# A change to a kernel

A Trainium2 kernel in raw Bass. Each change is traced through the code before it is run; then its result is given, and at the end why.

## The inputs

From the reference program:

~~~python
kernel_name = 'mk_decoder_preln_d1_seqx_r4_6cbac6'
~~~

The reference program's inputs, by name, type and shape:

~~~text
x: float32 [4, 512, 256]
ctx_1024: float32 [4, 1601, 256]
mask_BxSxS2_bk1: bool [4, 512, 1601]
L0_attn_W_in: float32 [1024, 256]
L0_attn_W_conv: float32 [512, 1, 4]
L0_attn_b_conv: float32 [512]
L0_attn_W_x: float32 [32, 512]
L0_attn_W_dt: float32 [512, 512]
L0_attn_b_dt: float32 [512]
L0_attn_W_out: float32 [256, 512]
L0_attn_A_log: float32 [512, 16]
L0_attn_D: float32 [512]
L0_xattn_Wq: float32 [256, 256]
L0_xattn_bq: float32 [256]
L0_xattn_Wk: float32 [256, 256]
L0_xattn_bk: float32 [256]
L0_xattn_Wv: float32 [256, 256]
L0_xattn_bv: float32 [256]
L0_xattn_Wo: float32 [256, 256]
L0_xattn_bo: float32 [256]
L0_ffn_Wg: float32 [8, 256]
L0_ffn_W1: float32 [8, 704, 256]
L0_ffn_W2: float32 [8, 704, 256]
L0_ffn_W3: float32 [8, 256, 704]
~~~

## The kernel

This version passes the check below. Parts that the changes do not touch are left out, as marked.

~~~python
from contextlib import ExitStack
import concourse.bass as bass
from concourse import mybir
F32 = mybir.dt.float32
F32R = mybir.dt.float32r
I32 = mybir.dt.int32
U32 = mybir.dt.uint32
U8 = mybir.dt.uint8
ACT = mybir.ActivationFunctionType
ALU = mybir.AluOpType
AX_X = mybir.AxisListType.X
P = 128
EPS = 1e-5
MASKED = -1000000000.0
NEG_HUGE = -3.0e38
def at(i, n=1):
    return bass.ds(i, n)
def wait(eng, sem, value):
    if isinstance(value, int) and value <= 0:
        return
    eng.wait_ge(sem, value)
def decoder_kernel(nc, io, dims):
    B, S, D, S2, DI, NST, TAPS, E, HF = dims
    KD = D // P
    KI = DI // P
    T = S // P
    G = B * T
    KC = -(-S2 // P)
    S2_LAST = S2 - (KC - 1) * P
    CH = -(-S2 // 4)
    CHUNKS = [(c * CH, min(S2, (c + 1) * CH)) for c in range(4)]
    KH = -(-HF // P)
    H_LAST = HF - (KH - 1) * P
    HH = HF // 2
    NT = (2 * B * S + E * (P - 1)) // P
    ffn_sorted = nc.dram_tensor("ffn_sorted", [NT * P, D], F32).ap()
    xn3_dram = nc.dram_tensor("xn3_dram", [G * P, D], F32).ap()
    b_dram = nc.dram_tensor("b_dram", [B, NST * S], F32).ap()
    top = ExitStack()
    with top:
        def sem(name):
            return top.enter_context(nc.semaphore(name))
        def buf(ctx, name, shape, dt=F32):
            return ctx.enter_context(nc.sbuf_tensor(name, shape, dt))
# ... lines 45 to 49 left out
STEADY = {
# ... lines 51 to 68 left out
FILL = {
# ... lines 70 to 76 left out
FIRST = {
# ... lines 78 to 83 left out
LAST = {
# ... lines 85 to 98 left out
DRAIN = {
# ... lines 100 to 111 left out
def mixer_phase(nc, io, dims, env, sem, buf):
    B, S, D, S2, DI, NST, TAPS, E, HF = dims
    KD, KI, T, KC = env["KD"], env["KI"], env["T"], env["KC"]
# ... lines 115 to 117 left out
    STEPS = KI * NST
    NPT = -(-KC // 4)
    NAV = -(-KC // 2)
    NB = 4
    HS = 8
    DS = 2
    QCH = len(CHUNKS)
    with ExitStack() as ctx:
        def sb(name, shape, dt=F32):
            return buf(ctx, name, shape, dt)
        def ps(name):
            return ctx.enter_context(nc.psum_tensor(name, [P, 512], F32))
# ... lines 130 to 179 left out
        CONV_BANKS = (pm[1], pm[0], pm[1], pm[0])
        RES_BANKS = (pm[1], pm[0], pm[1], pm[0])
        DT_BANKS = (pm[1], pm[0], pm[0], pm[0])
        xn_m = sim[:, 1, 0:T * D].rearrange("p (t d) -> p t d", t=T)
        XN = (xn_m, xn, xn)
# ... lines 185 to 198 left out
        LN = [{k: sem(f"ln{i}_{k}") for k in ("stat", "mv", "var", "log", "r0", "newton", "xn", "tr", "xT")}
              for i in range(3)]
        XNT = (xnT_m, xnT_a, xnT_a)
        LN_BANKS = (pm, pa, pa)
        def rows(b, t):
            return x_all[:, b * T + t, :]
        def of_row(t, b, j):
            return t[:, (b % 2) * KI + j, :]
        def ln_statistics(dve, i, b):
            s, (stat, mv, var, log, r, tmp) = LN[i], ln_buf[i]
            for t in range(T):
                nc.vector.bn_stats(stat[:, t, :], rows(b, t)).then_inc(s["stat"], 1)
            dve.wait_ge(s["stat"], b * T + T)
            for t in range(T):
                nc.vector.bn_aggr(mv[:, t, :], stat[:, t, :]).then_inc(s["mv"], 1)
            dve.wait_ge(s["mv"], b * T + T)
            nc.vector.tensor_scalar(var[:], mv[:, :, 1], EPS, None, ALU.add).then_inc(s["var"], 1)
        def ln_root(act, i, b):
            s, (stat, mv, var, log, r, tmp) = LN[i], ln_buf[i]
            act.wait_ge(s["var"], b + 1)
            nc.scalar.activation(log[:], var[:], ACT.Ln).then_inc(s["log"], 1)
            act.wait_ge(s["log"], b + 1)
            nc.scalar.activation(r[:], log[:], ACT.Exp, scale=-0.5).then_inc(s["r0"], 1)
# ... lines 222 to 235 left out
        def ln_transpose(pe, i, b, k):
            for t in range(T):
                pe.wait_ge(LN[i]["xn"], b * T + t + 1)
                last = nc.tensor.transpose(LN_BANKS[i][k][:, t * P:(t + 1) * P], XN[i][:, t, k * P:(k + 1) * P], ident[:])
            last.then_inc(LN[i]["tr"], 1)
        def ln_evacuate(act, i, b):
            for k in range(KD):
                act.wait_ge(LN[i]["tr"], b * KD + k + 1)
                nc.scalar.copy(XNT[i][:, k, :], LN_BANKS[i][k][:]).then_inc(LN[i]["xT"], 1)
        with nc.Block() as block:
            @block.sync
            def _(sp):
# ... lines 248 to 265 left out
                def context(b):
                    wait(sp, av_mm, b * T)
                    wait(sp, s_mm, b * QCH * T)
                    wait(sp, ctx_ld, b * 48)
                    full = (KC - 1) * P
                    sp.dma_start(ctx_t[:], io["ctxT"][b].rearrange("(k p) s -> p k s", p=P)).then_inc(ctx_ld, 16)
                    sp.dma_start(ctx_n[:, 0:KC - 1, :], io["ctx"][b, 0:full, :].rearrange(
                        "(c p) d -> p c d", p=P)).then_inc(ctx_ld, 16)
                    sp.dma_start(ctx_n[0:S2_LAST, KC - 1, :], io["ctx"][b, full:S2, :]).then_inc(ctx_ld, 16)
                def load_mask(b, q):
                    wait(sp, pick_ok, b * QCH * T + QCH * (q - 1))
                    wait(sp, mask_ld, 16 * (b * T + q))
                    sp.dma_start(mask[:, q % 2, 0:S2], io["mask"][b, q * P:(q + 1) * P, :]).then_inc(mask_ld, 16)
                def store_b(b):
                    sp.wait_ge(b_ev, b + 1)
                    sp.dma_start(b_dram[b].rearrange("(n s) -> n s", n=NST), b_row).then_inc(b_st, 16)
                def load_b(b, c):
                    sp.wait_ge(b_st, 16 * (b + 1))
                    n = NST // NB
                    wait(sp, u_ok, b * STEPS - NST + n * (c + 1))
                    wait(sp, b_ld, 16 * (b * NB + c))
                    sp.dma_start(b_all[:, c * n:(c + 1) * n, :], b_dram[at(b), c * n * S:(c + 1) * n * S].to_broadcast(
                        (P, n * S)).rearrange("p (n s) -> p n s", n=n)).then_inc(b_ld, 16)
                def store_tokens(b):
                    for t in range(T):
                        sp.wait_ge(LN[2]["xn"], b * T + t + 1)
                        sp.dma_start(xn3_dram[at(b * S + t * P, P), :], xn[:, t, :]).then_inc(tok_st, 16)
                store_b(0)
                for c in range(NB):
# ... lines 295 to 321 left out
            def _(pool):
# ... lines 323 to 336 left out
                def times_x(b, j):
                    pool.wait_ge(dt_ok, b * KI + j + 1)
                    wait(pool, yg_ok, b * KI + j - 1)
                    nc.gpsimd.tensor_tensor(dtx[:, j % 2, :], dt_[:, j % 2, :], of_row(xs, b, j), ALU.mult).then_inc(dtx_ok, 1)
                def body(b, scan, inp, att_, when):
                    a, m = b - 1, b + 1
                    for i in range(STEPS):
                        j, n = divmod(i, NST)
                        if scan:
                            if j == 0 and n % (NST // NB) == 0:
                                pool.wait_ge(b_ld, 16 * (b * NB + n // (NST // NB) + 1))
                            if n == 0:
                                pool.wait_ge(dtx_ok, b * KI + j + 1)
                            wait(pool, scan_ok, b * STEPS + i - 1)
                            nc.gpsimd.tensor_tensor(u[:, i % 2, :], dtx[:, j % 2, :], b_all[:, n, :],
                                                    ALU.mult).then_inc(u_ok, 1)
# ... lines 353 to 381 left out
            def _(act):
                def exp_and_ln():
                    nc.scalar.preload_act_table_set("natural_log_exp_and_others")
                exp_and_ln()
                def softplus(b, j):
                    act.wait_ge(dt_mm, b * KI + j + 1)
                    wait(act, dt_ok, b * KI + j)
                    if j == 0:
                        act.wait_ge(b_st, 16 * (b + 1))
                    z, e, n = DT_BANKS[j], dt_[:, j % 2, :], 3 * (b * KI + j)
                    nc.scalar.activation(e, z[:], ACT.Abs, bias=b_dt[:, j:j + 1]).then_inc(sp_step, 1)
                    nc.scalar.activation(sp_pos[:], z[:], ACT.Relu, bias=b_dt[:, j:j + 1]).then_inc(pos_ok, 1)
                    act.wait_ge(sp_step, n + 1)
                    nc.scalar.activation(e, e, ACT.Exp, scale=-1.0).then_inc(sp_step, 1)
                    act.wait_ge(sp_step, n + 2)
                    nc.scalar.activation(e, e, ACT.Ln, bias=1.0).then_inc(sp_step, 1)
                def copy_sums(b, j):
                    act.wait_ge(sum_ok, b * STEPS + NST * (j + 1))
                    nc.scalar.copy(dtx[:, j % 2, :], ysum[:]).then_inc(yT_ok, 1)
                def silus(m):
                    act.wait_ge(conv_step, (TAPS - 1) * (m * KI + KI))
                    for j in range(KI):
                        nc.scalar.activation(of_row(xs, m, j), of_row(xs, m, j), ACT.Silu).then_inc(silu_ok, 1)
                    act.wait_ge(res_ev, m * KI + KI)
                    for j in range(KI):
                        nc.scalar.activation(of_row(gate, m, j), of_row(gate, m, j), ACT.Silu).then_inc(res_ok, 1)
                    exp_and_ln()
                def body(b, scan, inp, att_, when):
                    a, m = b - 1, b + 1
                    exp_and_ln()
                    for i in range(STEPS):
                        j, n = divmod(i, NST)
                        if scan:
                            if i == 0 and not att_:
                                act.wait_ge(a_ok, 1)
                            if n == 0:
                                act.wait_ge(dt_ok, b * KI + j + 1)
                            wait(act, scan_ok, b * STEPS + i - DS + 1)
                            nc.scalar.activation(da[i % DS][:], dt_[:, j % 2, :], ACT.Exp,
                                                 scale=a_neg[:, j, n:n + 1]).then_inc(da_ok, 1)
# ... lines 422 to 504 left out
            def _(dve):
                def set_up_biases():
                    dve.wait_ge(ones_ok, 1)
                    dve.wait_ge(wa_ld, 16 * 9)
                    for k in range(KD):
                        nc.vector.tensor_scalar(bk_b[:, k, :], ones, b_qkv[:, 1, k:k + 1], None, ALU.mult).then_inc(bias_b, 1)
                        nc.vector.tensor_scalar(bv_b[:, k, :], ones, b_qkv[:, 2, k:k + 1], None, ALU.mult).then_inc(bias_b, 1)
                def set_up_products():
                    dve.wait_ge(setup_mm, 1)
                    flat = "p k d -> p (k d)"
                    nc.vector.tensor_copy(w_qk[:].rearrange(flat), pa[0][:, 0:KD * D]).then_inc(setup_ok, 1)
                    nc.vector.tensor_copy(w_vo[:].rearrange(flat), pa[1][:, 0:KD * D]).then_inc(setup_ok, 1)
                    nc.vector.tensor_copy(c_vo[:], pv[:, 0:D]).then_inc(setup_ok, 1)
                    nc.vector.tensor_copy(wq_bk[:], pv[:, D:D + KD]).then_inc(setup_ok, 1)
                    nc.vector.tensor_copy(bq_k[:], pv[:, D + KD:D + 2 * KD]).then_inc(setup_ok, 1)
                    nc.vector.tensor_scalar(neg_c0[:], pv[:, D + 2 * KD:D + 2 * KD + 1], -1.0, MASKED, ALU.mult,
                                            ALU.add).then_inc(setup_ok, 1)
                    dve.wait_ge(setup_ok, 6)
                def convolve(m, j):
                    x_ps, n = CONV_BANKS[j], (TAPS - 1) * (m * KI + j)
                    if isinstance(m, int) and m == 0:
                        dve.wait_ge(wi_ld, 48)
                    dve.wait_ge(tap_ok, m * KI + j + 1)
                    for s in range(1, TAPS):
                        if s > 1:
                            dve.wait_ge(conv_step, n + s - 1)
                        tail = of_row(xs, m, j)[:, s:S]
                        nc.vector.scalar_tensor_tensor(
                            out=tail, in0=x_ps[:, 0:S - s], scalar=w_conv[:, j, TAPS - 1 - s:TAPS - s],
                            in1=tail, op0=ALU.mult, op1=ALU.add).then_inc(conv_step, 1)
                def add_softplus(b, j):
                    dve.wait_ge(pos_ok, b * KI + j + 1)
                    dve.wait_ge(sp_step, 3 * (b * KI + j + 1))
                    nc.vector.tensor_tensor(dt_[:, j % 2, :], sp_pos[:], dt_[:, j % 2, :], ALU.add).then_inc(dt_ok, 1)
                def read_out(b, j):
                    dve.wait_ge(back_mm, b * KI + j + 1)
                    nc.vector.scalar_tensor_tensor(out=dtx[:, j % 2, :], in0=of_row(xs, b, j), scalar=d_skip[:, j:j + 1],
                                                   in1=ysum[:], op0=ALU.mult, op1=ALU.add).then_inc(y_ok, 1)
                    dve.wait_ge(y_ok, b * KI + j + 1)
                    if isinstance(b, int) and b == 0 and j == 0:
                        dve.wait_ge(res_st, 16)
                        dve.wait_ge(res_st, 16)
                    dve.wait_ge(res_ok, b * KI + j + 1)
                    nc.vector.tensor_tensor(yg[:, j, :], dtx[:, j % 2, :], of_row(gate, b, j), ALU.mult).then_inc(yg_ok, 1)
                def pick(a, q, c):
                    lo, hi = CHUNKS[c]
                    if c == 0:
                        dve.wait_ge(inv_ok, a * T + q + 1)
                    dve.wait_ge(s_mm, a * QCH * T + QCH * q + c + 1)
                    nc.vector.copy_predicated(sim[:, q % 2, lo:hi], mask[:, q % 2, lo:hi], pa[c % 2][:, 0:hi - lo]).then_inc(pick_ok, 1)
                def maximum(a, q):
                    dve.wait_ge(pick_ok, a * QCH * T + QCH * (q + 1))
                    nc.vector.reduce_max(row_max[:, q:q + 1], sim[:, q % 2, :], AX_X).then_inc(max_ok, 1)
                    dve.wait_ge(max_ok, a * T + q + 1)
                    nc.vector.tensor_scalar(row_max[:, q:q + 1], row_max[:, q:q + 1], -1.0, None,
                                            ALU.mult).then_inc(nmax_ok, 1)
                def body(b, scan, inp, att_, when):
                    a, m = b - 1, b + 1
                    for i in range(STEPS):
                        j, n = divmod(i, NST)
                        if scan:
                            dve.wait_ge(da_ok, b * STEPS + i + 1)
                            dve.wait_ge(u_ok, b * STEPS + i + 1)
                            wait(dve, sum_ok, b * STEPS + i - HS + 1)
                            if not att_ and i == HS - 4:
                                set_up_products()
# ... lines 571 to 606 left out
                        if att_:
# ... lines 608 to 610 left out
                            if i == when["ln_a_norm"]:
                                wait(dve, tok_st, 16 * T * a)
                                ln_normalise(dve, 1, a)
                            if i == when["row_const"]:
# ... lines 615 to 648 left out
            def _(pe):
# ... lines 650 to 670 left out
                def keep_warm(count, bank):
                    for _ in range(count):
                        nc.tensor.transpose(bank[:, 0:P], ident[:], ident[:])
                def project_in(m, j, k, bank, done):
                    last = nc.tensor.matmul(bank[:], w_in[:, k, j * P:(j + 1) * P], xnT_m[:, k, :],
                                            start=k == 0, stop=k == KD - 1)
                    if k == KD - 1:
                        last.then_inc(done, 1)
                def project_dt(b, j, k):
                    last = nc.tensor.matmul(DT_BANKS[j][:], w_dt[:, k, j * P:(j + 1) * P], of_row(xs, b, k),
                                            start=k == 0, stop=k == KI - 1)
                    if k == KI - 1:
                        last.then_inc(dt_mm, 1)
                def sum_state(b, i):
                    if i % NST == 0:
                        wait(pe, y_ok, b * KI + i // NST)
                    pe.wait_ge(scan_ok, b * STEPS + i + 1)
                    n = i % NST
                    for t in range(T):
                        last = nc.tensor.matmul(ysum[:, t * P:(t + 1) * P], h[:, i % HS, t * P:(t + 1) * P], ident[:],
                                                is_transpose=True, start=n == 0 and t == 0, stop=n == NST - 1 and t == T - 1)
                    last.then_inc(sum_ok, 1)
                def turn_sums(b, j):
                    pe.wait_ge(yT_ok, b * KI + j + 1)
                    for t in range(T):
                        last = nc.tensor.transpose(ysum[:, t * P:(t + 1) * P], dtx[:, j % 2, t * P:(t + 1) * P], ident[:])
                    last.then_inc(back_mm, 1)
                def sum_states(b, i, scan, att_, when):
                    def summed(n):
                        return max(0, min(2 * (n - when["y_turn"] - 1), n))
# ... lines 701 to 712 left out
                def mamba_in(b, i, scan, att_, when):
# ... lines 714 to 723 left out
                    for j in range(KI):
                        for k in range(KD):
                            if i == when["in_proj"][j][k]:
# ... lines 727 to 730 left out
                                elif j == 1 and k == 0 and scan:
                                    pe.wait_ge(pos_ok, b * KI + 2)
                                elif j >= 2 and k == 0:
                                    pe.wait_ge(conv_step, (TAPS - 1) * (m * KI + j - 1))
                                project_in(m, j, k, CONV_BANKS[j], ip_mm)
                    for j in range(KI):
                        for k in range(KD):
                            if i == when["res_proj"][j][k]:
                                if k == 0 and j == 0:
                                    pe.wait_ge(conv_step, (TAPS - 1) * (m * KI + 3))
                                elif k == 0 and j == 1 and scan:
                                    pe.wait_ge(pos_ok, b * KI + 3)
                                elif k == 0 and j == 1:
                                    pe.wait_ge(conv_step, (TAPS - 1) * (m * KI + 4))
                                elif k == 0:
                                    pe.wait_ge(res_ev, m * KI + j - 1)
                                project_in(m, KI + j, k, RES_BANKS[j], res_mm)
# ... lines 748 to 765 left out
                def mamba_rest(b, i, inp, att_, when):
                    for k in range(KI):
                        if i == when["dt_proj"][1][k]:
                            if k == 0 and inp:
                                pe.wait_ge(LN[0]["xT"], (b + 1) * KD + 1)
                            elif k == 0:
                                pe.wait_ge(pos_ok, b * KI)
                            project_dt(b, 1, k)
                        if i == when["dt_proj"][2][k]:
                            if k == 0 and inp:
                                pe.wait_ge(conv_step, (TAPS - 1) * ((b + 1) * KI + 4))
                            elif k == 0:
                                pe.wait_ge(pos_ok, b * KI + 2)
                            project_dt(b, 2, k)
                        if i == when["dt_proj"][3][k]:
                            if k == 0 and inp:
                                pe.wait_ge(res_ev, (b + 1) * KI + 4)
                            elif k == 0:
                                pe.wait_ge(pos_ok, b * KI + 3)
                            project_dt(b, 3, k)
                def attention(a, i, scan, inp, when):
                    b = a + 1
                    for t in range(T):
                        if i == when["out_proj"][t]:
                            if t == 0:
                                pe.wait_ge(yg_ok, a * KI + KI)
                                wait(pe, LN[2]["xT"], a * KD)
                            for j in range(KI):
                                last = nc.tensor.matmul(pa[t // 2][:, t % 2 * D:t % 2 * D + D], yg[:, j, t * P:(t + 1) * P],
# ... lines 795 to 801 left out
                    if i == when["query_const"]:
                        pe.wait_ge(LN[1]["xT"], a * KD + KD)
                        wait(pe, r_ok, a)
                        for t in range(T):
                            for k in range(KD):
# ... lines 807 to 816 left out
                    for q in range(T):
                        for c in range(QCH):
                            if i == when["score"][q][c]:
                                lo, hi = CHUNKS[c]
                                if q == 0 and c == 0:
                                    pe.wait_ge(q_ok, a * KD + KD)
                                    pe.wait_ge(ctx_ld, 48 * (a + 1))
                                if c >= 2:
                                    pe.wait_ge(pick_ok, QCH * (a * T + q) + c - 1)
                                elif q == 1:
                                    pe.wait_ge(pick_ok, QCH * a * T + c + 3)
                                elif q >= 2:
                                    pe.wait_ge(pt_ok, NPT * (a * T + q - 2) + c + 3)
                                for k in range(KD):
                                    last = nc.tensor.matmul(pa[c % 2][:, 0:hi - lo], xnT_a[:, k, q * P:(q + 1) * P],
                                                            ctx_t[:, k, lo:hi], start=k == 0, stop=k == KD - 1)
                                last.then_inc(s_mm, 1)
                        for g in range(NPT):
                            if i == when["p_turn"][q][g]:
                                if g == 0:
                                    pe.wait_ge(exp_ok, a * T + q + 1)
                                if g >= 2:
                                    pe.wait_ge(pt_ok, NPT * (a * T + q) + g - 1)
                                elif q < T - 1:
                                    pe.wait_ge(pick_ok, QCH * (a * T + q + 1) + g + 3)
                                else:
                                    pe.wait_ge(pt_ok, NPT * (a * T + q - 1) + g + 3)
                                for c in range(4 * g, min(4 * g + 4, KC)):
                                    w = P if c < KC - 1 else S2_LAST
                                    last = nc.tensor.transpose(pa[g % 2][0:w, (c - 4 * g) * P:(c - 4 * g + 1) * P],
                                                               sim[:, q % 2, c * P:c * P + w], ident[:])
                                last.then_inc(pt_mm, 1)
                        for g in range(NAV):
                            if i == when["av"][q][g]:
                                if q > 0 and g == 0:
                                    pe.wait_ge(x2_ok, a * T + q)
                                elif g == 0:
                                    pe.wait_ge(c_ok, a + 1)
                                pe.wait_ge(pt_ok, NPT * (a * T + q) + g // 2 + 1)
                                for c in range(2 * g, min(2 * g + 2, KC)):
                                    w = P if c < KC - 1 else S2_LAST
                                    for k in range(KD):
                                        last = nc.tensor.matmul(pv[:, k * P:(k + 1) * P], ctx_n[0:w, c, k * P:(k + 1) * P],
# ... lines 860 to 883 left out
                def body(b, scan, inp, att_, when):
                    for i in range(STEPS):
                        if not scan and not att_ and i == 0:
                            pe.wait_ge(id_ok, 1)
                        keep_warm(when["warm"].get(i, 0), pm[1] if att_ else da[0])
                        if scan or att_ and i < NST:
                            sum_states(b, i, scan, att_, when)
                        if att_:
                            attention(b - 1, i, scan, inp, when)
                        if scan:
                            mamba_rest(b, i, inp, att_, when)
                        if inp:
                            mamba_in(b, i, scan, att_, when)
                body(-1, False, True, False, FILL)
                body(0, True, True, False, FIRST)
                for b in range(1, B - 1):
                    body(b, True, True, True, STEADY)
                body(B - 1, True, False, True, LAST)
                body(B, False, False, True, DRAIN)
def routed_ffn_phase(nc, io, dims, env, sem, buf):
    B, S, D, S2, DI, NST, TAPS, E, HF = dims
    KD, G, KH, H_LAST, HH, NT = (env[k] for k in ("KD", "G", "KH", "H_LAST", "HH", "NT"))
    x_all, ident, scores = env["x_all"], env["ident"], env["scores"]
    ffn_sorted, xn3_dram = env["ffn_sorted"], env["xn3_dram"]
    NGU = KD * HF
    NW = 2 * NGU + KH * D
    PARTS = ((0, 2 * NGU), (2 * NGU, NW))
    COLS = NT + NT % 2
    LOOP = NT + 2
    WLD = 16 * 5
    with ExitStack() as ctx:
        def sb(name, shape, dt=F32):
            return buf(ctx, name, shape, dt)
        w_raw = sb("w_raw", [P, 2, NW])
        w_hi = sb("w_hi", [P, 2 * NW], F32R)
        w_lo = sb("w_lo", [P, 2 * NW], F32R)
        tok_in = sb("tok_in", [P, 2, D])
        tok = sb("tok", [P, NT, D])
        tokT_hi = sb("tokT_hi", [P, 2, KD * P], F32R)
        tokT_lo = sb("tokT_lo", [P, 2, KD * P], F32R)
        act_ = sb("act_", [P, HF])
        hid = sb("hid", [P, 2, KH * P])
        hidT_hi = sb("hidT_hi", [P, KH, P], F32R)
        hidT_lo = sb("hidT_lo", [P, KH, P], F32R)
        y_sb = sb("y_sb", [P, 2, D])
        tri = sb("tri", [P, P])
        ones = sb("ones2", [P, P])
        iot = sb("iot", [P, P], I32)
        iot_f = sb("iot_f", [P, P])
        num = sb("num", [P, G], I32)
        num_f = sb("num_f", [P, G])
# ... lines 935 to 940 left out
        w_top = sb("w_top", [P, 2, G])
        first = sb("first", [P, 2, G])
        w_low = sb("w_low", [P, 2, G])
        w_part = sb("w_part", [P, 2, G])
# ... lines 945 to 948 left out
        both = sb("both", [P, G, E])
# ... lines 950 to 963 left out
        y_two = tok[:, 0:G, :]
        place_row = w_lo[:, NW:NW + 2 * G * P].rearrange("p (k g m) -> p k g m", k=2, g=G)
        place_tile = w_lo[:, 0:2 * G * COLS].rearrange("p (k g t) -> p k g t", k=2, g=G)
        hot_tile = tok[:].rearrange("p i d -> p (i d)")[:, 0:2 * G * COLS].rearrange("p (k g t) -> p k g t", k=2, g=G)
        tile_end = sb("tile_end", [1, E + 4], I32)
        silu_scrap = sb("silu_scrap", [P, 1])
        pool_scrap2 = sb("pool_scrap2", [P, 16])
        def ps(name, n=512):
            return ctx.enter_context(nc.psum_tensor(name, [P, n], F32))
        ps_g = [ps("ps_g0"), ps("ps_g1")]
        ps_u = [ps("ps_u0"), ps("ps_u1")]
        ps_x, ps_h0, ps_h1, ps_y = ps("ps_x"), ps("ps_h0"), ps("ps_h1"), ps("ps_y")
        iota_ok, tri_zero, tri_ok, one_ok = (sem(n) for n in ("iota_ok", "tri_zero", "tri_ok", "one_ok"))
        step, mask_ok, rank_mm, pos_ok2, tab_ok = (sem(n) for n in ("step", "mask_ok", "rank_mm", "pos_ok2", "tab_ok"))
        tile_hot, row_hot, id_mm, id_ok = (sem(n) for n in ("tile_hot", "row_hot", "id_mm", "tok_id_ok"))
        out_st = sem("out_st")
        first_ld, wts_ld = ([sem(f"{n}{p}") for p in range(2)] for n in ("first_ld", "wts_ld"))
        hi_ok, w_ok = sem("hi_ok"), sem("w_ok")
        tile_ld, y_st = ([sem(f"{n}{p}") for p in range(2)] for n in ("tile_ld", "y_st"))
        PAIRS = 4
        tok_ld = [sem(f"tok_ld{n}") for n in range(PAIRS)]
        AHEAD = 4
        def so_far(i, p):
            return i * 8 + 16 - 8 * p
        x_mm, xT_hi, xT_lo, gu_mm, silu2_ok, hid_ok, h_mm, hT_hi, hT_lo, y_mm, y_ok2 = (
            sem(n) for n in ("x_mm", "xT_hi", "xT_lo", "gu_mm", "silu2_ok", "hid_ok", "h_mm", "hT_hi", "hT_lo", "y_mm",
                             "y_ok2"))
        low_ld, up_ld, comb = sem("low_ld"), [sem(f"up_ld{g}") for g in range(G // 2)], sem("comb")
        low_in = sem("low_in")
        def load_expert(eng, e, p, done):
            w, full, last = w_raw[:, p, :], (KH - 1) * P, NW - D
            for n, src in enumerate((io["w1T"], io["w2T"])):
                eng.dma_start(w[:, n * NGU:(n + 1) * NGU].rearrange("p (k h) -> p k h", k=KD),
                              src[at(e)].rearrange("a (k p) h -> p (a k) h", p=P)).then_inc(done, 16)
            eng.dma_start(w[:, 2 * NGU:last].rearrange("p (c d) -> p c d", d=D),
                          io["w3T"][at(e), 0:full, :].rearrange("a (c p) d -> p (a c) d", p=P)).then_inc(done, 16)
            for half in range(2):
                eng.dma_start(w[half * H_LAST:(half + 1) * H_LAST, last:NW],
                              io["w3T"][at(e), full:HF, :].rearrange("a p d -> p (a d)")).then_inc(done, 16)
        def gathered(i):
            return 32 * (i // (2 * PAIRS) + 1) - (16 if i == NT - 1 and NT % 2 else 0)
        def reload(eng, e, p, done):
            eng.wait_ge(w_ok, 2 * e + 2)
            load_expert(eng, e + 2, p, done)
        with nc.Block() as block:
            @block.sync
            def _(sp):
                load_expert(sp, 0, 0, first_ld[0])
                load_expert(sp, 1, 1, first_ld[1])
                def load(i, q):
                    come = gathered(i) if isinstance(i, int) else (i - q) * (16 // PAIRS) + 32
                    sp.wait_ge(tok_ld[q // 2], come)
                    sp.dma_start(tok_in[:, q % 2, :], tok[:, at(i), :].rearrange("p a d -> p (a d)")
                                 ).then_inc(tile_ld[q % 2], 16)
                def store(i, p):
                    sp.wait_ge(y_ok2, i + 1)
                    sp.dma_start(ffn_sorted[at(i * P, P), :], y_sb[:, p, :]).then_inc(y_st[p], 16)
                for e in range(2):
                    reload(sp, e, e, first_ld[e])
                def store_and_load(i, q):
                    store(i, q % 2)
                    load(i + AHEAD, (q + AHEAD) % GROUP)
                GROUP = 2 * PAIRS
                LAST = (NT - AHEAD) // GROUP * GROUP
# ... lines 1028 to 1040 left out
            def _(pool):
# ... lines 1042 to 1051 left out
                def split(e, p):
                    for n, (lo, hi) in enumerate(PARTS):
                        nc.gpsimd.tensor_copy(w_hi[:, p * NW + lo:p * NW + hi], w_raw[:, p, lo:hi]).then_inc(hi_ok, 1)
                        pool.wait_ge(hi_ok, 2 * e + n + 1)
                        take_wait()
                        nc.gpsimd.tensor_tensor(w_lo[:, p * NW + lo:p * NW + hi], w_raw[:, p, lo:hi],
                                                w_hi[:, p * NW + lo:p * NW + hi].bitcast(F32), ALU.subtract).then_inc(w_ok, 1)
                taken = [0]
                def take_wait():
                    k = taken[0] % 16
                    nc.gpsimd.tensor_tensor(pool_scrap2[:, k:k + 1], ident[:, 0:1], ident[:, 0:1], ALU.mult)
                    taken[0] += 1
                def next_expert(e, p, loaded, count):
                    last_tile = pool.value_load(tile_end[0:1, at(e - 2)], min_val=1, max_val=NT)
                    pool.wait_ge(y_mm, last_tile)
                    take_wait()
                    pool.wait_ge(loaded, count)
                    take_wait()
                    split(e, p)
# ... lines 1071 to 1084 left out
                        reload(pool, 2 * j + p, p, wts_ld[p])
                for p in range(2):
                    next_expert(E - 2 + p, p, wts_ld[p], WLD * (E // 2 - 2))
                def fetch(y, k, done):
                    for g in range(G):
                        pool.indirect_dma_start(y[:, g, :], None, ffn_sorted,
                                                bass.IndirectOffsetOnAxis(ap=pos[:, k, g:g + 1], axis=0)).then_inc(done(g), 16)
                def stored(n):
                    for p in range(2):
                        stores = pool.value_load(tile_end[0:1, E + 2 * p + n:E + 2 * p + n + 1], min_val=1, max_val=NT)
                        pool.wait_ge(y_st[p], stores * 16)
                        take_wait()
                pool.wait_ge(pos_ok2, 1)
                stored(0)
                fetch(y_one, 0, lambda g: low_ld)
                stored(1)
                fetch(y_two, 1, lambda g: up_ld[g // 2])
            @block.scalar
            def _(act):
                def round_tokens(i, p):
                    act.wait_ge(x_mm, i + 1)
                    wait(act, gu_mm, 2 * (i - 1))
                    nc.scalar.copy(tokT_hi[:, p, :], ps_x[:, 0:KD * P]).then_inc(xT_hi, 1)
                def silu(i):
                    for c in range(2):
                        act.wait_ge(gu_mm, 2 * i + c + 1)
                        wait(act, hid_ok, 2 * (i - 1) + c + 1)
                        nc.scalar.activation(act_[:, c * HH:(c + 1) * HH], ps_g[c][:, 0:HH], ACT.Silu).then_inc(silu2_ok, 1)
                def round_hidden(i):
                    act.wait_ge(h_mm, 2 * i + 2)
                    wait(act, y_mm, i)
                    nc.scalar.copy(hidT_hi[:, 0:4, :], ps_h0[:].rearrange("p (c m) -> p c m", c=4)).then_inc(hT_hi, 1)
                    nc.scalar.copy(hidT_hi[:, 4:KH, :], ps_h1[:, 0:(KH - 4) * P].rearrange("p (c m) -> p c m", m=P)
                                   ).then_inc(hT_hi, 1)
                for p in range(2):
                    act.wait_ge(first_ld[p], WLD)
                    for lo, hi in PARTS:
                        nc.scalar.copy(w_hi[:, p * NW + lo:p * NW + hi], w_raw[:, p, lo:hi]).then_inc(hi_ok, 1)
                nc.scalar.activation(silu_scrap[:], ident[:, 0:1], ACT.Silu)
                round_tokens(0, 0)
                round_tokens(1, 1)
                silu(0)
                def pair(i):
                    for k in range(2):
                        round_hidden(i + k - 1)
                        round_tokens(i + k + 1, k)
                        silu(i + k)
                pair(1)
                with act.Fori(3, NT - 2, 2) as i:
                    pair(i)
                round_hidden(NT - 3)
                round_tokens(NT - 1, 0)
# ... lines 1137 to 1141 left out
            def _(dve):
                count = [0]
                def chain(ins):
                    ins.then_inc(step, 1)
                    count[0] += 1
                    dve.wait_ge(step, count[0])
                def over_e(t):
                    return t.unsqueeze(2).to_broadcast([P, G, E])
                def over_g(t):
                    return t.unsqueeze(1).to_broadcast([P, G, E])
# ... lines 1152 to 1169 left out
                dve.wait_ge(one_ok, 3)
                chain(nc.vector.tensor_copy(tot[:], ps_u[0][:, 0:G * E].rearrange("p (g e) -> p e g", e=E)))
                flat = "p e g -> p (e g)"
                chain(nc.vector.tensor_tensor_scan(inc[:].rearrange(flat), seg[:].rearrange(flat), tot[:].rearrange(flat),
                                                   0.0, ALU.mult, ALU.add))
                chain(nc.vector.tensor_tensor(tot[:], inc[:], tot[:], ALU.subtract))
                chain(nc.vector.tensor_tensor(slot[:], ps_g[0][:, 0:G * E].rearrange("p (g e) -> p g e", e=E),
                                              tot[:].rearrange("p e g -> p g e"), ALU.add))
                chain(nc.vector.tensor_copy(cnt_f[:], inc[:, :, G - 1]))
# ... lines 1179 to 1186 left out
                for k in range(2):
                    chain(nc.vector.tensor_tensor(eq[:], oh[:, k, :, :], slot[:], ALU.mult))
                    chain(nc.vector.reduce_sum(pos_f[:, k, :], eq[:], AX_X))
                chain(nc.vector.tensor_tensor(first[:, 0, :], pos_f[:, 0, :], pos_f[:, 1, :], ALU.is_lt))
                chain(nc.vector.tensor_scalar(first[:, 1, :], first[:, 0, :], -1.0, 1.0, ALU.mult, ALU.add))
                chain(nc.vector.tensor_tensor(w_part[:, 0, :], pos_f[:, 0, :], pos_f[:, 1, :], ALU.min))
                chain(nc.vector.tensor_tensor(pos_f[:, 1, :], pos_f[:, 0, :], pos_f[:, 1, :], ALU.max))
# ... lines 1194 to 1204 left out
                    nc.vector.tensor_tensor(place_tile[:, k, :, :], hot_tile[:, k],
                                            num_f[:].unsqueeze(2).to_broadcast(hot), ALU.mult).then_inc(tile_hot, 1)
                    for g in range(0, G, G // 2):
                        hot_r = [P, G // 2, P]
                        nc.vector.tensor_tensor(place_row[:, k, g:g + G // 2, :], iot_f[:].unsqueeze(1).to_broadcast(hot_r),
                                                r_f[:, k, g:g + G // 2].unsqueeze(2).to_broadcast(hot_r), ALU.is_equal
                                                ).then_inc(row_hot, 1)
                for k in range(2):
                    chain(nc.vector.tensor_tensor(w_part[:, 0, :], w_top[:, 0, :], first[:, k, :], ALU.mult))
                    chain(nc.vector.tensor_tensor(w_part[:, 1, :], w_top[:, 1, :], first[:, 1 - k, :], ALU.mult))
                    chain(nc.vector.tensor_tensor(w_low[:, k, :], w_part[:, 0, :], w_part[:, 1, :], ALU.add))
                dve.wait_ge(id_mm, 1)
                nc.vector.tensor_copy(tok_id[:], ps_y[:, 0:NT]).then_inc(id_ok, 1)
                shape = [1, LOOP, E]
                chain(nc.vector.tensor_tensor(ge[:], tile_id[:].unsqueeze(2).to_broadcast(shape),
                                              tend[0:1, :].unsqueeze(1).to_broadcast(shape), ALU.is_ge))
                chain(nc.vector.reduce_sum(tile_e[:], ge[:], AX_X))
                chain(nc.vector.tensor_scalar(tile_e[:], tile_e[:], float(E - 1), None, ALU.min))
                chain(nc.vector.tensor_copy(tile_end[:, 0:E], tend[0:1, :]))
                chain(nc.vector.tensor_scalar(tile_end[:, E:E + 2], tend[0:1, E - 2:E], 1.0, None, ALU.add))
                chain(nc.vector.tensor_copy(tile_end[:, E + 2:E + 4], tend[0:1, E - 2:E]))
                chain(nc.vector.tensor_scalar(tile_end[:, E:E + 4], tile_end[:, E:E + 4], 1, None, ALU.arith_shift_right))
                nc.vector.tensor_copy(tile_expert[:], tile_e[:]).then_inc(tab_ok, 1)
                def multiply(i, p):
                    for c in range(2):
                        dve.wait_ge(silu2_ok, 2 * i + c + 1)
                        wait(dve, h_mm, 2 * (i - 1))
                        if c == 1:
                            nc.vector.tensor_tensor(hid[:, p, HF:KH * P], act_[:, HF - H_LAST:HF],
                                                    ps_u[c][:, HH - H_LAST:HH], ALU.mult)
                        nc.vector.tensor_tensor(hid[:, p, c * HH:(c + 1) * HH], act_[:, c * HH:(c + 1) * HH],
                                                ps_u[c][:, 0:HH], ALU.mult).then_inc(hid_ok, 1)
                def rest_of_tokens(i, p):
                    dve.wait_ge(xT_hi, i + 1)
                    wait(dve, gu_mm, 2 * (i - 1))
                    nc.vector.tensor_tensor(tokT_lo[:, p, :], ps_x[:, 0:KD * P], tokT_hi[:, p, :].bitcast(F32),
                                            ALU.subtract).then_inc(xT_lo, 1)
                def rest_of_hidden(i):
                    wait(dve, y_mm, i)
                    dve.wait_ge(hT_hi, 2 * i + 1)
                    for c, n, bank in ((0, 4, ps_h0), (4, KH - 5, ps_h1)):
                        if c:
                            dve.wait_ge(hT_hi, 2 * i + 2)
                        nc.vector.tensor_tensor(hidT_lo[:, c:c + n, :], bank[:, 0:n * P].rearrange("p (c m) -> p c m", m=P),
                                                hidT_hi[:, c:c + n, :].bitcast(F32), ALU.subtract).then_inc(hT_lo, 1)
                    low_half = hidT_hi[H_LAST:P, KH - 1, :]
                    nc.vector.tensor_tensor(low_half, ps_h1[H_LAST:P, (KH - 5) * P:(KH - 4) * P], low_half.bitcast(F32),
                                            ALU.subtract).then_inc(hT_lo, 1)
                def evacuate(i, p):
                    dve.wait_ge(y_mm, i + 1)
                    wait(dve, y_st[p], so_far(i - 2, p))
                    nc.vector.tensor_copy(y_sb[:, p, :], ps_y[:, 0:D]).then_inc(y_ok2, 1)
                def split_rest(e):
                    for n, (lo, hi) in enumerate(PARTS):
                        dve.wait_ge(hi_ok, 2 * e + n + 1)
                        nc.vector.tensor_tensor(w_lo[:, e * NW + lo:e * NW + hi], w_raw[:, e, lo:hi],
                                                w_hi[:, e * NW + lo:e * NW + hi].bitcast(F32), ALU.subtract).then_inc(w_ok, 1)
                split_rest(0)
                rest_of_tokens(0, 0)
# ... lines 1264 to 1266 left out
                def pair(i):
                    for k in range(2):
                        rest_of_hidden(i + k - 1)
                        rest_of_tokens(i + k + 1, k)
                        multiply(i + k, 1 - k)
                        evacuate(i + k - 1, k)
                def add_lower(first, last):
                    dve.wait_ge(low_ld, 16 * G)
                    for g in range(first, last):
                        nc.vector.scalar_tensor_tensor(out=x_all[:, g, :], in0=y_one[:, g, :], scalar=w_low[:, 0, g:g + 1],
                                                       in1=x_all[:, g, :], op0=ALU.mult, op1=ALU.add).then_inc(low_in, 1)
# ... lines 1278 to 1300 left out
            def _(pe):
                def keep_warm(count):
                    for _ in range(count):
                        nc.tensor.transpose(ps_g[1][:, 0:P], ident[:], ident[:])
                keep_warm(36)
                pe.wait_ge(mask_ok, 1)
                pe.wait_ge(tri_ok, 1)
                pe.wait_ge(one_ok, 3)
                flat = "p g e -> p (g e)"
                nc.tensor.matmul(ps_g[0][:, 0:G * E], tri[:], both[:].rearrange(flat), start=True, stop=True)
                nc.tensor.matmul(ps_u[0][:, 0:G * E], ones[:], both[:].rearrange(flat), start=True, stop=True).then_inc(rank_mm, 1)
                keep_warm(55)
                for k in range(2):
                    pe.wait_ge(tile_hot, k + 1)
                    for g in range(G):
                        if g % (G // 2) == 0:
                            pe.wait_ge(row_hot, 2 * k + g // (G // 2) + 1)
                        last = nc.tensor.matmul(ps_y[:, 0:COLS], place_row[:, k, g, :], place_tile[:, k, g, :],
                                                start=k == 0 and g == 0, stop=k == 1 and g == G - 1)
                last.then_inc(id_mm, 1)
                keep_warm(28)
                pe.wait_ge(tab_ok, 1)
                def expert(i):
                    return pe.value_load(tile_expert[0:1, at(i)], min_val=0, max_val=E - 1)
                def transpose_tokens(i, p):
                    if isinstance(i, int) and i < AHEAD:
                        pe.wait_ge(tok_ld[i // 2 % PAIRS], gathered(i))
                        x = tok[:, i, :]
                    else:
                        pe.wait_ge(tile_ld[p], so_far(i - AHEAD, p))
                        x = tok_in[:, p, :]
                    wait(pe, xT_lo, i)
                    for k in range(KD):
                        last = nc.tensor.transpose(ps_x[:, k * P:(k + 1) * P], x[:, k * P:(k + 1) * P], ident[:])
                    last.then_inc(x_mm, 1)
                def gate_up(i, p, e):
                    pe.wait_ge(w_ok, 2 * e + 1)
                    pe.wait_ge(xT_lo, i + 1)
                    parts = ((tokT_hi, w_hi), (tokT_hi, w_lo), (tokT_lo, w_hi))
                    for c in range(2):
                        wait(pe, hid_ok, 2 * (i - 1) + c + 1)
                        for out, first in ((ps_g[c], c * HH), (ps_u[c], NGU + c * HH)):
                            for k in range(KD):
                                for n, (x, w) in enumerate(parts):
                                    last = nc.tensor.matmul(out[:, 0:HH], x[:, p, k * P:(k + 1) * P],
                                                            w[:, at(e % 2 * NW + (first + k * HF), HH)],
                                                            start=k == 0 and n == 0, stop=k == KD - 1 and n == 2)
                        last.then_inc(gu_mm, 1)
                def transpose_hidden(i, p):
                    pe.wait_ge(hid_ok, 2 * i + 2)
                    wait(pe, hT_lo, 3 * i)
                    for c in range(4):
                        last = nc.tensor.transpose(ps_h0[:, c * P:(c + 1) * P], hid[:, p, c * P:(c + 1) * P], ident[:])
                    last.then_inc(h_mm, 1)
                    for c in range(4, KH):
                        last = nc.tensor.transpose(ps_h1[:, (c - 4) * P:(c - 3) * P], hid[:, p, c * P:(c + 1) * P], ident[:])
                    last.then_inc(h_mm, 1)
                def down(i):
                    e = expert(i)
                    pe.wait_ge(w_ok, 2 * e + 2)
                    wait(pe, y_ok2, i)
                    pe.wait_ge(hT_lo, 3 * i + 3)
                    parts = ((hidT_hi, w_hi), (hidT_hi, w_lo), (hidT_lo, w_hi))
                    for c in range(KH):
                        for n, (x, w) in enumerate(parts if c < KH - 1 else parts[0:2]):
                            last = nc.tensor.matmul(ps_y[:, 0:D], x[:, c, :],
                                                    w[:, at(e % 2 * NW + (2 * NGU + c * D), D)],
                                                    start=c == 0 and n == 0, stop=c == KH - 1 and n == 1)
                    last.then_inc(y_mm, 1)
                transpose_tokens(0, 0)
                transpose_tokens(1, 1)
                gate_up(0, 0, expert(0))
                def pair(i):
                    for k in range(2):
                        e = expert(i + k)
                        transpose_hidden(i + k - 1, k)
                        transpose_tokens(i + k + 1, k)
                        gate_up(i + k, 1 - k, e)
                        down(i + k - 1)
# ... lines 1380 to 1391 left out
def kernel(x, ctx_1024, mask_BxSxS2_bk1, L0_attn_W_in, L0_attn_W_conv, L0_attn_b_conv, L0_attn_W_x, L0_attn_W_dt,
# ... lines 1393 to 1397 left out
    def lay(a, *axes):
        a = np.asarray(a)
        return np.ascontiguousarray(a.transpose(axes) if axes else a)
    def columns(a):
        return lay(np.asarray(a).reshape(-1, P), 1, 0)
    B, S, D = x.shape
    S2 = ctx_1024.shape[1]
    DI, NST = L0_attn_A_log.shape
    TAPS = L0_attn_W_conv.shape[2]
    E, HF, _ = L0_ffn_W1.shape
# ... lines 1408 to 1430 left out
    io = {k: nc.dram_tensor(f"in_{k}", a.shape, mybir.dt.from_np(a.dtype), kind="ExternalInput").ap()
          for k, a in arrays.items()}
    io["out"] = nc.dram_tensor("out", [B * S, D], F32, kind="ExternalOutput").ap()
    decoder_kernel(nc, io, (B, S, D, S2, DI, NST, TAPS, E, HF))
    result = run_bass_kernel_spmd(nc, [{f"in_{k}": a for k, a in arrays.items()}], core_ids=[0])
    return result.results[0]["out"].reshape(B, S, D)
~~~

## The check

Each version is built for the chip and then run in the instruction-level simulator with its race detector on. The run must end, and the outputs must be finite and agree with the reference within bounds. A version can fail by a data race, a semaphore race, a deadlock, NaN or inf, wrong values, a read of memory that it has not written, or a refusal by the build. The simulator fills memory that was never written with NaN and refuses most reads of bytes that still belong to an earlier tile. The race detector takes semaphore waits and drains, with what follows from them, as order. Queue order serves between TensorE's matmuls and transposes, except in the row-tile case below; on another engine it does not order a compute instruction's write after an earlier compute instruction's read, whatever the distance. It also counts as data races, when nothing orders them, two engines on one PSUM bank and 32-partition quadrant, reads included; two matmuls from different row tiles of one tiling mode into one bank and quadrant; and two Pool instructions in which different Q7 cores both read or both write the same 16 partitions, the cores being counted from each operand's start partition. A wait on an engine's compute instruction covers its earlier compute instructions. Most reads of SBUF or PSUM bytes last written under another tensor's name are refused, padding included.

## Change 1, to the kernel above

~~~diff
--- before.py
+++ after.py
@@ -907,6 +907,8 @@
     ffn_sorted, xn3_dram = env["ffn_sorted"], env["xn3_dram"]
     NGU = KD * HF
     NW = 2 * NGU + KH * D
+    COLS_GU = ((0, 512), (512, 1024), (1024, 2 * HF))
+    UP1 = 1024 - HF
     PARTS = ((0, 2 * NGU), (2 * NGU, NW))
     COLS = NT + NT % 2
     LOOP = NT + 2
@@ -990,10 +992,11 @@
                              "y_ok2"))
         low_ld, up_ld, comb = sem("low_ld"), [sem(f"up_ld{g}") for g in range(G // 2)], sem("comb")
         low_in = sem("low_in")
+        g_mm = sem("g_mm")
         def load_expert(eng, e, p, done):
             w, full, last = w_raw[:, p, :], (KH - 1) * P, NW - D
             for n, src in enumerate((io["w1T"], io["w2T"])):
-                eng.dma_start(w[:, n * NGU:(n + 1) * NGU].rearrange("p (k h) -> p k h", k=KD),
+                eng.dma_start(w[:, 0:2 * NGU].rearrange("p (k h) -> p k h", k=KD)[:, :, n * HF:(n + 1) * HF],
                               src[at(e)].rearrange("a (k p) h -> p (a k) h", p=P)).then_inc(done, 16)
             eng.dma_start(w[:, 2 * NGU:last].rearrange("p (c d) -> p c d", d=D),
                           io["w3T"][at(e), 0:full, :].rearrange("a (c p) d -> p (a c) d", p=P)).then_inc(done, 16)
@@ -1106,10 +1109,11 @@
                     wait(act, gu_mm, 2 * (i - 1))
                     nc.scalar.copy(tokT_hi[:, p, :], ps_x[:, 0:KD * P]).then_inc(xT_hi, 1)
                 def silu(i):
-                    for c in range(2):
-                        act.wait_ge(gu_mm, 2 * i + c + 1)
-                        wait(act, hid_ok, 2 * (i - 1) + c + 1)
-                        nc.scalar.activation(act_[:, c * HH:(c + 1) * HH], ps_g[c][:, 0:HH], ACT.Silu).then_inc(silu2_ok, 1)
+                    act.wait_ge(g_mm, i + 1)
+                    wait(act, hid_ok, 2 * i)
+                    nc.scalar.activation(act_[:, 0:512], ps_g[0][:], ACT.Silu).then_inc(silu2_ok, 1)
+                    act.wait_ge(gu_mm, 2 * i + 1)
+                    nc.scalar.activation(act_[:, 512:HF], ps_g[1][:, 0:HF - 512], ACT.Silu).then_inc(silu2_ok, 1)
                 def round_hidden(i):
                     act.wait_ge(h_mm, 2 * i + 2)
                     wait(act, y_mm, i)
@@ -1226,14 +1230,14 @@
                 chain(nc.vector.tensor_scalar(tile_end[:, E:E + 4], tile_end[:, E:E + 4], 1, None, ALU.arith_shift_right))
                 nc.vector.tensor_copy(tile_expert[:], tile_e[:]).then_inc(tab_ok, 1)
                 def multiply(i, p):
-                    for c in range(2):
-                        dve.wait_ge(silu2_ok, 2 * i + c + 1)
-                        wait(dve, h_mm, 2 * (i - 1))
-                        if c == 1:
-                            nc.vector.tensor_tensor(hid[:, p, HF:KH * P], act_[:, HF - H_LAST:HF],
-                                                    ps_u[c][:, HH - H_LAST:HH], ALU.mult)
-                        nc.vector.tensor_tensor(hid[:, p, c * HH:(c + 1) * HH], act_[:, c * HH:(c + 1) * HH],
-                                                ps_u[c][:, 0:HH], ALU.mult).then_inc(hid_ok, 1)
+                    dve.wait_ge(silu2_ok, 2 * i + 2)
+                    wait(dve, h_mm, 2 * (i - 1))
+                    nc.vector.tensor_tensor(hid[:, p, 0:UP1], act_[:, 0:UP1], ps_g[1][:, HF - 512:512], ALU.mult).then_inc(hid_ok, 1)
+                    dve.wait_ge(gu_mm, 2 * i + 2)
+                    nc.vector.tensor_tensor(hid[:, p, HF:KH * P], act_[:, HF - H_LAST:HF],
+                                            ps_u[0][:, HF - UP1 - H_LAST:HF - UP1], ALU.mult)
+                    nc.vector.tensor_tensor(hid[:, p, UP1:HF], act_[:, UP1:HF], ps_u[0][:, 0:HF - UP1],
+                                            ALU.mult).then_inc(hid_ok, 1)
                 def rest_of_tokens(i, p):
                     dve.wait_ge(xT_hi, i + 1)
                     wait(dve, gu_mm, 2 * (i - 1))
@@ -1337,15 +1341,21 @@
                     pe.wait_ge(w_ok, 2 * e + 1)
                     pe.wait_ge(xT_lo, i + 1)
                     parts = ((tokT_hi, w_hi), (tokT_hi, w_lo), (tokT_lo, w_hi))
-                    for c in range(2):
-                        wait(pe, hid_ok, 2 * (i - 1) + c + 1)
-                        for out, first in ((ps_g[c], c * HH), (ps_u[c], NGU + c * HH)):
-                            for k in range(KD):
-                                for n, (x, w) in enumerate(parts):
-                                    last = nc.tensor.matmul(out[:, 0:HH], x[:, p, k * P:(k + 1) * P],
-                                                            w[:, at(e % 2 * NW + (first + k * HF), HH)],
-                                                            start=k == 0 and n == 0, stop=k == KD - 1 and n == 2)
-                        last.then_inc(gu_mm, 1)
+                    for c, out in enumerate((ps_g[0], ps_g[1], ps_u[0])):
+                        lo, hi = COLS_GU[c]
+                        if c == 0:
+                            wait(pe, silu2_ok, 2 * (i - 1) + 1)
+                        elif c == 1:
+                            wait(pe, silu2_ok, 2 * i)
+                            wait(pe, hid_ok, 2 * (i - 1) + 1)
+                        else:
+                            wait(pe, hid_ok, 2 * i)
+                        for k in range(KD):
+                            for n, (x, w) in enumerate(parts):
+                                last = nc.tensor.matmul(out[:, 0:hi - lo], x[:, p, k * P:(k + 1) * P],
+                                                        w[:, at(e % 2 * NW + (k * 2 * HF + lo), hi - lo)],
+                                                        start=k == 0 and n == 0, stop=k == KD - 1 and n == 2)
+                        last.then_inc(gu_mm if c else g_mm, 1)
                 def transpose_hidden(i, p):
                     pe.wait_ge(hid_ok, 2 * i + 2)
                     wait(pe, hT_lo, 3 * i)
~~~

### Trace

1. Hunks in order.
- Constants: `COLS_GU` gives three column ranges and `UP1 = 1024 - HF`.
- A new semaphore, `g_mm`.
- `load_expert`: w1 and w2 now interleave per k inside `w_raw[:, p, 0:2*NGU]`.
- `silu`: one 512-wide activation from `ps_g[0]` and one from the head of `ps_g[1]`, with new waits on `g_mm`, `hid_ok` and `gu_mm`.
- `multiply`: reads the tail of `ps_g[1]`, then `ps_u[0]`, with a new wait on `gu_mm`.
- `gate_up`: three output banks in place of four, with waits on `silu2_ok` and `hid_ok`, and increments on `g_mm` and `gu_mm`.

2. Sizes. `low_half = hidT_hi[H_LAST:P, KH - 1, :]` and the two-half load of w3's last rows put H_LAST at 64. `rest_of_hidden` uses `KH - 5` as a nonzero count, so KH is at least 6. The printed input shapes give HF = 704, so KH = 6, and D = 256 (KD = 2). Then the ranges are 0–512, 512–1024 and 1024–1408, with widths 512, 512 and 384, and UP1 = 320. A larger KH (HF = 832) would make the third range 640 wide, over one bank; 704 is the fitting size. The Trainium skill (PSUM) limits one matmul output to one 2 KiB bank, 512 fp32; 512 and 384 fit.

3. Weight layout. Does each reader follow the new order? The destination is `w[:, 0:2 * NGU].rearrange("p (k h) -> p k h", k=KD)[:, :, n * HF:(n + 1) * HF]`, so h = 1408 and w1 of row k sits at k*1408 + 0..703, w2 at k*1408 + 704..1407. The source is [128, KD, HF], the same shape. `gate_up` reads at `e % 2 * NW + (k * 2 * HF + lo)` for `hi - lo` columns: k = 1, lo = 512 reads 1920..2431, inside that row's 1408..2815. The last read, k = 1, lo = 1024, ends at 2816 = 2*NGU. The splits by `PARTS` work position for position, so w_hi and w_lo hold the same order. The w3 area from 2*NGU on is untouched. Five DMAs of 16 still make `WLD`. The two w loads write disjoint bytes and the dims after dim 0 step inside the partition row.

4. Values. Bank `ps_g[0]` holds gate 0..511. Bank `ps_g[1]` holds gate 512..703 in columns 0..191 and up 0..319 in columns 192..511. Bank `ps_u[0]` holds up 320..703 in columns 0..383. `silu` reads `ps_g[0][:]` into act_ 0..511 and `ps_g[1][:, 0:HF - 512]` (192 columns) into act_ 512..703. `multiply` reads `ps_g[1][:, HF - 512:512]`, columns 192..511, 320 wide, against act_ 0..319: correct. The second product takes act_ 320..703 with `ps_u[0][:, 0:384]`: correct. The duplicate `hid[:, p, HF:KH * P]` is columns 704..767 = act_ 640..703 times `ps_u[0]` columns 320..383, which are up 640..703. All 768 columns of hid are written. Each product has just one PSUM input.

5. Accumulation. Each bank holds one group per tile, with `start` at k = 0, n = 0 and `stop` at k = KD-1, n = 2. The three groups are in three different banks, and c = 1 covers gate and up in one group, so one group's start does not clear another's bits. The set-up matmuls and `keep_warm` precede on the same PE queue.

6. First tile. `gate_up(0)`: the wait values are -1, 0, -1, 0, all skipped by `value <= 0`. Could an earlier reader of ps_g[0] or ps_u[0] still run? DVE's `tot` and `slot` reads of those banks are chained before `tab_ok`, and PE has `pe.wait_ge(tab_ok, 1)`. After c = 0, g_mm = 1; after c = 1, gu_mm = 1; after c = 2, gu_mm = 2. `silu(0)` waits g_mm 1, then gu_mm 1; silu2_ok becomes 2. `multiply(0)` waits silu2_ok 2, writes hid_ok 1, waits gu_mm 2, writes hid_ok 2. No party waits on a later one.

7. Middle tile, i = 5. PE: `transpose_hidden(4)` waits hid_ok 10. c = 0 waits silu2_ok 9, the first activation of tile 4, which is the only reader of ps_g[0]. c = 1 waits silu2_ok 10 and hid_ok 9, the two readers of ps_g[1]. c = 2 waits hid_ok 10, the last of tile 4's reads of ps_u[0]; the unincremented duplicate product is earlier on DVE and is covered by that wait.
ACT: g_mm 6 and hid_ok 10, so every read of act_ by tile 4 is finished before act_ is overwritten; then gu_mm 11, reached by c = 1 of tile 5 only. DVE: silu2_ok 12, then gu_mm 12.

8. Bank collisions. Does DVE read ps_g[1] while ACT does? `dve.wait_ge(silu2_ok, 2 * i + 2)` closes it: the second activation has completed. Does PE write it meanwhile? The next write needs hid_ok 2(i-1)+1, so it follows. While PE writes ps_u[0], ACT and DVE are on ps_g banks only, and DVE takes ps_u[0] after gu_mm 2i+2. PE's write of ps_g[1] is ordered before DVE's read through gu_mm 2i+1 and the activation.

9. Other users of the counts. gu_mm still rises by two per tile, so `wait(act, gu_mm, 2 * (i - 1))` and DVE's same wait mean tiles 0..i-2 are through, which frees tokT slot p; the final increment is on the tile's last matmul. hid_ok still rises by two, and `transpose_hidden` at 2i+2 stays whole. The hid slot is guarded by `wait(dve, h_mm, 2 * (i - 1))`, standing before all three writes. Each of g_mm, gu_mm, silu2_ok and hid_ok has one incrementing engine that increments in order, so no wait can be met by a foreign increment.

10. Last tile. NT odd is suggested by the printed tails; the tails on ACT, DVE and PE are partly left out, but they call these same functions whose counts per call are unchanged. g_mm is met by one increment per gate_up and one wait per silu. In the pair order, PE's `gate_up(i)` precedes `down(i-1)`; ACT's `silu(i)` and DVE's `multiply(i)` come after their round and rest work of tile i-1, which needs only `h_mm` and `y_mm` of earlier downs. No cycle forms.

11. Weight reuse. `next_expert` waits y_mm to last_tile before overwriting w_hi and w_lo; the gate_up of those tiles is earlier on PE than that down, so the wider reads are finished. `gate_up` waits w_ok 2e+1, which covers all 2*NGU columns of part 0. One more semaphore is small; the full count is not printed.

12. Weighing. No fault was found. The riskiest new access is DVE's read of ps_g[1] columns 192..511, in a bank shared with ACT's activation; `dve.wait_ge(silu2_ok, 2 * i + 2)` and PE's hid_ok wait of c = 1 close it. The forecast is a pass.

Verdict before the run: it passes the check (chance of passing: 91 in 100).

### Result

The version passed the check. It also gave the right result on a Trainium2 chip.

## Why change 1 passed

A near version failed with a data race:

~~~text
PsumBankConflict: PSUM bank conflict (core 0): Activation READ(ps_g1) and the earlier DVE READ(ps_g1) both use PSUM bank 1, partitions 0-31, and nothing orders them: the earlier instruction is DVE instruction #792 and engine Activation is only synchronized with DVE instructions through #790.
Prior Instruction I-8242 : DVE TensorTensor wait:S[gu_mm]>=1 out=[dt.float32@hid_set:[[1536, 128], [1, 320]]] in=[dt.float32@act__set:[[704, 128], [1, 320]], dt.float32@ps_g1_set+192:[[512, 128], [1, 320]]] op=AluOpType.mult  update:S[hid_ok]++1
[cut]
~~~

From that version to this one:

~~~diff
--- before.py
+++ after.py
@@ -1231,9 +1231,7 @@
                 nc.vector.tensor_copy(tile_expert[:], tile_e[:]).then_inc(tab_ok, 1)
                 def multiply(i, p):
-                    dve.wait_ge(silu2_ok, 2 * i + 1)
-                    dve.wait_ge(gu_mm, 2 * i + 1)
+                    dve.wait_ge(silu2_ok, 2 * i + 2)
                     wait(dve, h_mm, 2 * (i - 1))
                     nc.vector.tensor_tensor(hid[:, p, 0:UP1], act_[:, 0:UP1], ps_g[1][:, HF - 512:512], ALU.mult).then_inc(hid_ok, 1)
-                    dve.wait_ge(silu2_ok, 2 * i + 2)
                     dve.wait_ge(gu_mm, 2 * i + 2)
                     nc.vector.tensor_tensor(hid[:, p, HF:KH * P], act_[:, HF - H_LAST:HF],
~~~

The riskiest place is bank `ps_g[1]`, which now holds gate columns 512..703 in 0..191 and up columns 0..319 in 192..511. ACT reads the first part in `ps_g[1][:, 0:HF - 512]`, DVE the second in `ps_g[1][:, HF - 512:512]`. The columns differ, but the Trainium skill (PSUM) states that two engines on one bank and quadrant collide, reads against reads included.

`dve.wait_ge(silu2_ok, 2 * i + 2)` keeps them apart: it is met only when the second activation has completed. PE's next write of the bank waits `wait(pe, silu2_ok, 2 * i)` and `wait(pe, hid_ok, 2 * (i - 1) + 1)`, so it follows both readers. `ps_u[0]` is written again only after `wait(pe, hid_ok, 2 * i)`.

In the near version the first product waited `2 * i + 1` on `silu2_ok` and on `gu_mm`; the wait for the second activation came after it. The message shows that product, I-8242, waiting `gu_mm` >= 1 and reading `ps_g1_set+192`, and names an Activation read of `ps_g1` as unordered with it. Both engines were released by the same `gu_mm` count, and nothing ordered one read against the other. The moved wait is the fix. This version passed the simulator and, as a separate result, was right on the chip; the near version on a chip is not run.

The trace in hindsight. The forecast was right. Step 8 decided it, by closing the DVE read of `ps_g[1]` with the `silu2_ok` wait at 2i+2.

False in step 8: "ACT and DVE are on ps_g banks only". `gate_up(i)` needs `xT_lo` only up to i+1, so ACT may be reading `ps_x` in `round_tokens(i+1)` meanwhile; `ps_u[0]` is still untouched. False in step 10: "needs only `h_mm` and `y_mm`". `rest_of_hidden(i-1)` also waits `hT_hi`, up to 2i, which ACT supplies first, so no cycle follows. Nor does `h_mm` come from a down: `transpose_hidden(i-1)` raises it, before `gate_up(i)` on PE.

The message's 704-wide `act_` row and 320-wide product confirm 704 and UP1 = 320. Step 10 partly rested on left-out tails; the run ended.

To carry over. When matmul outputs are repacked so that two engines read different columns of one PSUM bank, check that a semaphore orders the two reads themselves; a shared wait on the matmul does not order them.
